# Reordering the Vector and GpSimd programs in the layer-norm phase: earlier tile statistics, earlier residual and bias prefetch, and evictions for every tile

A Trainium2 kernel in raw Bass for eight cores, reviewed for correctness before it was run.

## The reference

~~~python
import numpy as np
import jax
import jax.numpy as jnp
def _softmax(x, axis=-1):
    return jax.nn.softmax(x, axis=axis)
def _gelu(x):
    return jax.nn.gelu(x, approximate=True)
def _silu(x):
    return jax.nn.silu(x)
def _sigmoid(x):
    return jax.nn.sigmoid(x)
def _layernorm(x, axis=-1, eps=1e-5):
    m = jnp.mean(x, axis=axis, keepdims=True)
    v = jnp.var(x, axis=axis, keepdims=True)
    return (x - m) / jnp.sqrt(v + eps)
def _scatter_add(tgt, idx, src, axis=0):
    return tgt.at[idx].add(src)
def _segment_sum(src, seg, n):
    return jax.ops.segment_sum(src, seg, n)
kernel_name = 'mk_seq_preln_d1_jaxref_4096_51372c'
def setup_inputs(seed: int = 0):
    np.random.seed(seed)
    _w = jnp.asarray
    def _L0_attn_setup():
        import jax, jax.numpy as jnp
        import numpy as np
        B, C, L = (64, 512, 4096)
        key = jax.random.key(seed)
        x = jax.random.normal(key, (B, C, L), dtype=jnp.float32)
        return {'x': x}
    _L0_attn_in = _L0_attn_setup()
    def _L0_ffn_setup():
        import jax, jax.numpy as jnp
        import numpy as np
        B, S, DIN, DOUT = (4, 2048, 4096, 4096)
        key = jax.random.key(seed)
        k1, k2, k3 = jax.random.split(key, 3)
        x = jax.random.normal(k1, (B, S, DIN), dtype=jnp.float32)
        bound_w = 1.0 / np.sqrt(DIN)
        weight = jax.random.uniform(k2, (DOUT, DIN), minval=-bound_w, maxval=bound_w, dtype=jnp.float32)
        bias = jax.random.uniform(k3, (DOUT,), minval=-bound_w, maxval=bound_w, dtype=jnp.float32)
        kk = jnp.asarray(1.0, dtype=jnp.float32)
        aa = jnp.asarray(1.0, dtype=jnp.float32)
        return {'x': x, 'weight': weight, 'bias': bias, 'kk': kk, 'aa': aa}
    _L0_ffn_in = _L0_ffn_setup()
    _d = {
        "L0_attn_x": _L0_attn_in["x"],
        "L0_ffn_weight": _L0_ffn_in["weight"],
        "L0_ffn_bias": _L0_ffn_in["bias"],
        "L0_ffn_kk": _L0_ffn_in["kk"],
        "L0_ffn_aa": _L0_ffn_in["aa"],
    }
    _x0 = _d["L0_attn_x"]
    _d["L0_attn_x"] = jax.random.normal(jax.random.fold_in(jax.random.key(seed), 1), (1, 8192, 4096), dtype=_x0.dtype)
    del _x0
    return _d
def reference(L0_attn_x, L0_ffn_weight, L0_ffn_bias, L0_ffn_kk, L0_ffn_aa):
    def _L0_attn_ref(x):
        import jax, jax.numpy as jnp
        import numpy as np
        B, C, L = (64, 512, 4096)
        b, c, l = x.shape
        q = jnp.transpose(x, (2, 0, 1))
        scale = jnp.asarray(c, x.dtype) ** 0.5
        scores = jnp.einsum('lnc,lmc->lnm', q, q) / scale
        prob = jax.nn.softmax(scores, axis=-1)
        msg = jnp.einsum('lnm,lmc->lnc', prob, q)
        return x + jnp.transpose(msg, (1, 2, 0))
    def _L0_ffn_ref(x, weight, bias, kk, aa):
        import jax, jax.numpy as jnp
        import numpy as np
        B, S, DIN, DOUT = (4, 2048, 4096, 4096)
        w_b = aa * jnp.tanh(kk * weight)
        y = jnp.einsum('bsi,oi->bso', x, w_b)
        return y + bias
    x = L0_attn_x
    x = x + _L0_attn_ref(_layernorm(x, axis=-1))
    x = x + _L0_ffn_ref(_layernorm(x, axis=-1), L0_ffn_weight, L0_ffn_bias, L0_ffn_kk, L0_ffn_aa)
    return x
~~~

## The kernel before

This version passed the check below.

~~~python
import contextlib
import numpy as np
import ml_dtypes
import concourse.bass as bass
import concourse.mybir as mybir
from concourse.bass_utils import run_bass_kernel_spmd
F32 = mybir.dt.float32
BF16 = mybir.dt.bfloat16
I32 = mybir.dt.int32
AF = mybir.ActivationFunctionType
ALU = mybir.AluOpType
EPS = 1e-5
NCORES = 8
D = 4096
TOK = 1024
NT = TOK // 128
NO = D // 512
PPB = 16
PW = 1024
NCH = 4
CW = D // NCH
RING = 4
NBANK = 6
NRB = 4
RS_MAGIC = float(0x5F1FFFF9)
RS_A = 2.38924456
RS_C = 0.703952253
RS_B = 3.0 / (RS_C * RS_C)
RS_K = 0.5 * RS_C * RS_C * RS_C
_NC_CACHE = {}
ARRIVAL = [("x", 0), ("w", 1), ("x", 1), ("w", 3), ("x", 2), ("w", 3), ("x", 3), ("w", 3),
           ("x", 4), ("w", 3), ("x", 5), ("w", 8), ("x", 6), ("w", 6), ("x", 7)]
JOIN = [1, 4, 7, 10, 13, 16]
EARLY = 5
JOIN6 = 4
JOIN7 = 9
POOL_TILES = 6
def tensor_order():
    todo = []
    joined = []
    for p in range(PPB + 1):
        for t, j in enumerate(JOIN):
            if j == p:
                todo.append(("T", t))
                todo += [("U", t, 0, q) for q in range(p)]
                joined.append(t)
        if p < PPB:
            todo += [("U", t, 0, p) for t in joined]
    for p in range(PPB):
        for t, j in ((6, JOIN6), (7, JOIN7)):
            if j == p:
                todo.append(("T", t))
                todo += [("U", t, 0, q) for q in range(PPB)]
        todo += [("U", t, 1, p) for t in range(EARLY)]
    for ot in range(1, NO):
        for t in range(EARLY if ot == 1 else 0, NT):
            todo += [("U", t, ot, p) for p in range(PPB)]
    return todo
def build_nc():
    nc = bass.Bass("TRN2", target_bir_lowering=False)
    x_h = nc.dram_tensor("x", [TOK, D], F32, kind="ExternalInput")
    w_h = nc.dram_tensor("wpieces", [NO * PPB * 128, PW], F32, kind="ExternalInput")
    br_h = nc.dram_tensor("biasrow", [1, D], F32, kind="ExternalInput")
    kk_h = nc.dram_tensor("kk", [128, 1], F32, kind="ExternalInput")
    aa_h = nc.dram_tensor("aa", [128, 1], F32, kind="ExternalInput")
    id_h = nc.dram_tensor("ident", [128, 128], BF16, kind="ExternalInput")
    y_h = nc.dram_tensor("y", [TOK, D], F32, kind="ExternalOutput")
    es = contextlib.ExitStack()
    def sb(name, shape, dt):
        return es.enter_context(nc.sbuf_tensor(name, shape, dt))
    h2T = sb("h2T", [128, NT * D], BF16)
    wp = [sb(f"wp{i}", [128, PPB * PW], BF16) for i in range(2)]
    xs = [sb(f"xs{i}", [128, D], F32) for i in range(2)]
    h2b = sb("h2b", [128, D], BF16)
    wr = [sb(f"wr{i}", [128, PW], F32) for i in range(RING)]
    rb = [sb(f"rb{i}", [128, 512], F32) for i in range(NRB)]
    outs = [sb(f"outs{i}", [128, 512], F32) for i in range(NRB)]
    bb = [sb(f"bb{i}", [128, 512], F32) for i in range(2)]
    kk = sb("kk_sb", [128, 1], F32)
    aa = sb("aa_sb", [128, 1], F32)
    aak = sb("aak", [128, 1], F32)
    ident = sb("ident_sb", [128, 128], BF16)
    stats = sb("stats", [128, 48], F32)
    mv = sb("mv", [128, 2], F32)
    sc = sb("sc", [128, 8], F32)
    late = [h2T[:, (4 + 2 * i) * D:(6 + 2 * i) * D].bitcast(F32) for i in range(2)]
    x_of = [xs[0], xs[1], late[0], late[1], xs[0], xs[1], xs[0], xs[1]]
    before = {4: 0, 5: 1, 6: 4, 7: 5}
    cf = [sb(f"cf{i}", [128, 2], F32) for i in range(2)]
    s1a = sb("s1a", [128, NT], F32)
    b1a = sb("b1a", [128, NT], F32)
    acc = [es.enter_context(nc.psum_tensor(f"acc{i}", [128, 512], F32)) for i in range(NBANK)]
    ptr = [es.enter_context(nc.psum_tensor(f"ptr{i}", [128, CW], BF16)) for i in range(2)]
    def sem(name):
        return es.enter_context(nc.semaphore(name))
    s_const = sem("s_const")
    s_x = [[sem(f"s_x{i}_{c}") for c in range(NCH)] for i in range(4)]
    s_w = [sem(f"s_w{i}") for i in range(RING)]
    s_rb = [sem(f"s_rb{i}") for i in range(NRB)]
    s_bb = [sem(f"s_bb{i}") for i in range(2)]
    s_y = [sem(f"s_y{i}") for i in range(NRB)]
    s_z = [sem(f"s_z{i}") for i in range(NRB)]
    s_cf = sem("s_cf")
    s_nA = sem("s_nA")
    s_nP = sem("s_nP")
    s_tr = sem("s_tr")
    s_eA = sem("s_eA")
    s_eD = sem("s_eD")
    s_wt = sem("s_wt")
    s_grp = sem("s_grp")
    s_ev = sem("s_ev")
    todo = tensor_order()
    closed, bank_of, bank_free = [], {}, {}
    free = [(i, 0) for i in range(NBANK)]
    for u in todo:
        if u[0] == "U" and u[3] == 0:
            bank_of[u[1], u[2]], bank_free[u[1], u[2]] = free.pop(0)
        if u[0] == "U" and u[3] == PPB - 1:
            closed.append((u[1], u[2]))
            free.append((bank_of[u[1], u[2]], len(closed)))
    nth = {g: i for i, g in enumerate(closed)}
    last_of = {ot: max(nth[g] for g in closed if g[1] == ot) for ot in range(NO)}
    NG = len(closed)
    def act_chunks(t):
        return (0, 1) if t < POOL_TILES else (0, 1, 2, 3)
    nA, nP = {}, {}
    for t in range(NT):
        for c in range(NCH):
            if c in act_chunks(t):
                nA[t, c] = len(nA) + 1
            else:
                nP[t, c] = len(nP) + 1
    def wait_normalized(eng, t, c):
        if (t, c) in nA:
            eng.wait_ge(s_nA, nA[t, c])
        else:
            eng.wait_ge(s_nP, nP[t, c])
    def wait_transposed(eng, t, c):
        eng.wait_ge(s_eA if c % 2 == 0 else s_eD, 2 * t + c // 2 + 1)
    block = es.enter_context(nc.Block())
    @block.sync
    def _(sync):
        sync.dma_start(ident[:, :], id_h[:, :]).then_inc(s_const, 16)
        sync.dma_start(kk[:, :], kk_h[:, :]).then_inc(s_const, 16)
        sync.dma_start(aa[:, :], aa_h[:, :]).then_inc(s_const, 16)
        def load_x(t):
            for c in range(NCH):
                if t in before:
                    wait_normalized(sync, before[t], c)
                sync.dma_start(x_of[t][:, c * CW:(c + 1) * CW],
                               x_h[t * 128:(t + 1) * 128, c * CW:(c + 1) * CW]).then_inc(s_x[t % 4][c], 16)
        def load_w(w):
            if w >= RING:
                sync.wait_ge(s_wt, w - RING + 1)
            sync.dma_start(wr[w % RING][:, :],
                           w_h[w * 128:(w + 1) * 128, :]).then_inc(s_w[w % RING], 16)
        w = 0
        for kind, n in ARRIVAL:
            if kind == "x":
                load_x(n)
            else:
                for _ in range(n):
                    load_w(w)
                    w += 1
        while w < NO * PPB:
            load_w(w)
            w += 1
        for i in range(NG - NT, NG):
            t, ot = closed[i]
            sync.wait_ge(s_ev, i + 1)
            sync.dma_start(y_h[t * 128:(t + 1) * 128, ot * 512:(ot + 1) * 512],
                           outs[i % NRB][:, :]).then_inc(s_z[i % NRB], 16)
        for i in range(NRB):
            sync.wait_ge(s_y[i], 16 * ((NG - NT) // NRB))
            sync.wait_ge(s_z[i], 16 * (NT // NRB))
    @block.gpsimd
    def _(gpsimd):
        def normalize(t):
            gpsimd.wait_ge(s_cf, t + 1)
            for c in (2, 3):
                if t > 0:
                    gpsimd.wait_ge(s_tr, 4 * (t - 1) + c + 1)
                gpsimd.tensor_scalar(h2b[:, c * CW:(c + 1) * CW], x_of[t][:, c * CW:(c + 1) * CW],
                                     cf[t % 2][:, 0:1], cf[t % 2][:, 1:2],
                                     ALU.mult, ALU.add).then_inc(s_nP, 1)
        def load_bias(ot):
            if ot >= 2:
                gpsimd.wait_ge(s_ev, last_of[ot - 2] + 1)
            gpsimd.dma_start(bb[ot % 2][:, :],
                             bass.AP(br_h, ot * 512, [[0, 128], [1, 512]])).then_inc(s_bb[ot % 2], 16)
        def load_res(i):
            t, ot = closed[i]
            if i >= NRB:
                gpsimd.wait_ge(s_ev, i - NRB + 1)
            gpsimd.dma_start(rb[i % NRB][:, :],
                             x_h[t * 128:(t + 1) * 128, ot * 512:(ot + 1) * 512]).then_inc(s_rb[i % NRB], 16)
        for t in range(POOL_TILES):
            normalize(t)
        load_bias(0)
        load_bias(1)
        for i in range(NRB):
            load_res(i)
        for i in range(NG):
            t, ot = closed[i]
            gpsimd.wait_ge(s_ev, i + 1)
            if i < NG - NT:
                gpsimd.dma_start(y_h[t * 128:(t + 1) * 128, ot * 512:(ot + 1) * 512],
                                 outs[i % NRB][:, :]).then_inc(s_y[i % NRB], 16)
            if i + NRB < NG:
                load_res(i + NRB)
            for o in range(2, NO):
                if last_of[o - 2] == i:
                    load_bias(o)
    @block.vector
    def _(vector):
        def rsqrt(v, y, tmp):
            vector.tensor_scalar(y.bitcast(I32), v.bitcast(I32), -0.5, RS_MAGIC, ALU.mult, ALU.add)
            vector.drain()
            vector.tensor_scalar(tmp, y, y, v, ALU.mult, ALU.mult)
            vector.drain()
            vector.scalar_tensor_tensor(y, tmp, -RS_A, y, ALU.add, ALU.mult)
            vector.drain()
            vector.tensor_scalar(tmp, y, y, v, ALU.mult, ALU.mult)
            vector.drain()
            vector.scalar_tensor_tensor(y, tmp, -RS_B, y, ALU.add, ALU.mult)
            vector.drain()
        def coefficients(t):
            p = t % 2
            for c in range(NCH):
                vector.wait_ge(s_x[t % 4][c], 16 * (t // 4 + 1))
                for j in range(2):
                    k = 2 * c + j
                    vector.bn_stats(stats[:, 6 * k:6 * k + 6], x_of[t][:, 512 * k:512 * (k + 1)])
            vector.drain()
            vector.bn_aggr(mv[:, 0:2], stats[:, 0:48])
            vector.drain()
            mean, var = mv[:, 0:1], mv[:, 1:2]
            v, y, tmp, s6 = sc[:, 0:1], sc[:, 1:2], sc[:, 2:3], sc[:, 3:4]
            s1 = s1a[:, t:t + 1]
            vector.tensor_scalar(v, var, EPS, None, ALU.add)
            vector.drain()
            rsqrt(v, y, tmp)
            vector.tensor_scalar(s1, y, 2.0 * RS_K, 1.0, ALU.mult, ALU.add)
            vector.tensor_scalar(b1a[:, t:t + 1], y, mean, -2.0 * RS_K, ALU.mult, ALU.mult)
            vector.drain()
            vector.tensor_scalar(tmp, var, s1, s1, ALU.mult, ALU.mult)
            vector.drain()
            vector.tensor_scalar(v, tmp, EPS, None, ALU.add)
            vector.drain()
            rsqrt(v, y, tmp)
            if t >= 2:
                for c in range(NCH):
                    wait_normalized(vector, t - 2, c)
            vector.tensor_scalar(cf[p][:, 0:1], y, s1, aak[:, :], ALU.mult, ALU.mult)
            vector.drain()
            vector.tensor_scalar(cf[p][:, 1:2], cf[p][:, 0:1], mean, -1.0,
                                 ALU.mult, ALU.mult).then_inc(s_cf, 1)
        def evict_transposed(t):
            for c in (1, 3):
                vector.wait_ge(s_tr, 4 * t + c + 1)
                vector.tensor_copy(h2T[:, t * D + c * CW:t * D + (c + 1) * CW],
                                   ptr[1][:, :]).then_inc(s_eD, 1)
        def evict(i):
            t, ot = closed[i]
            r, o = rb[i % NRB], outs[i % NRB]
            vector.wait_ge(s_rb[i % NRB], 16 * (i // NRB + 1))
            vector.wait_ge(s_bb[ot % 2], 16 * (ot // 2 + 1))
            vector.scalar_tensor_tensor(r[:, :], r[:, :], s1a[:, t:t + 1], bb[ot % 2][:, :],
                                        ALU.mult, ALU.add)
            vector.drain()
            if i >= NG - NT + NRB:
                vector.wait_ge(s_z[i % NRB], 16 * ((i - NG + NT) // NRB))
            elif i >= NRB:
                vector.wait_ge(s_y[i % NRB], 16 * (i // NRB))
            vector.wait_ge(s_grp, i + 1)
            vector.scalar_tensor_tensor(o[:, :], acc[bank_of[t, ot]][:, :], b1a[:, t:t + 1], r[:, :],
                                        ALU.add, ALU.add).then_inc(s_ev, 1)
        vector.wait_ge(s_const, 48)
        vector.tensor_scalar(aak[:, :], aa[:, :], RS_K, None, ALU.mult)
        done = 0
        for t in range(NT):
            coefficients(t)
            evict_transposed(t)
            if t >= 5:
                upto = next((j for j, u in enumerate(todo) if u == ("T", t + 1)), len(todo))
                n = sum(1 for u in todo[:upto] if u[0] == "U" and u[3] == PPB - 1) if t + 1 < NT else done
                while done < n:
                    evict(done)
                    done += 1
        while done < NG:
            evict(done)
            done += 1
    @block.scalar
    def _(scalar):
        def tanh_piece(w):
            ot, p = divmod(w, PPB)
            if p == 0 and ot >= 2:
                scalar.wait_ge(s_grp, last_of[ot - 2] + 1)
            scalar.wait_ge(s_w[w % RING], 16 * (w // RING + 1))
            scalar.activation(wp[ot % 2][:, p * PW:(p + 1) * PW], wr[w % RING][:, :],
                              AF.Tanh, bias=0.0, scale=kk[:, :]).then_inc(s_wt, 1)
        def normalize(t):
            scalar.wait_ge(s_cf, t + 1)
            for c in act_chunks(t):
                if t > 0:
                    scalar.wait_ge(s_tr, 4 * (t - 1) + c + 1)
                scalar.activation(h2b[:, c * CW:(c + 1) * CW], x_of[t][:, c * CW:(c + 1) * CW],
                                  AF.Identity, bias=cf[t % 2][:, 1:2],
                                  scale=cf[t % 2][:, 0:1]).then_inc(s_nA, 1)
        def evict_transposed(t):
            for c in (0, 2):
                scalar.wait_ge(s_tr, 4 * t + c + 1)
                scalar.copy(h2T[:, t * D + c * CW:t * D + (c + 1) * CW],
                            ptr[0][:, :]).then_inc(s_eA, 1)
        scalar.wait_ge(s_const, 48)
        w = 0
        tile = 0
        for kind, n in ARRIVAL:
            if kind == "w":
                for _ in range(n):
                    tanh_piece(w)
                    w += 1
                normalize(tile)
                evict_transposed(tile)
                tile += 1
        normalize(tile)
        evict_transposed(tile)
        while w < NO * PPB:
            tanh_piece(w)
            w += 1
    @block.tensor
    def _(tensor):
        tensor.wait_ge(s_const, 48)
        for _ in range(60):
            tensor.matmul(acc[0][:, 0:128], ident[:, :], ident[:, :], start=True, stop=True)
        seen_w = 0
        seen_t = set()
        for u in todo:
            if u[0] == "T":
                t = u[1]
                for c in range(NCH):
                    wait_normalized(tensor, t, c)
                    i = 4 * t + c
                    if i >= 2:
                        wait_transposed(tensor, (i - 2) // 4, (i - 2) % 4)
                    for q in range(8):
                        mm = tensor.transpose(ptr[i % 2][:, q * 128:(q + 1) * 128],
                                              h2b[:, c * CW + q * 128:c * CW + (q + 1) * 128], ident[:, :])
                    mm.then_inc(s_tr, 1)
                continue
            _, t, ot, p = u
            if ot * PPB + p >= seen_w:
                seen_w = ot * PPB + p + 1
                tensor.wait_ge(s_wt, seen_w)
            if (t, p // 4) not in seen_t:
                seen_t.add((t, p // 4))
                wait_transposed(tensor, t, p // 4)
            if p == 0 and bank_free[t, ot]:
                tensor.wait_ge(s_ev, bank_free[t, ot])
            for q in range(2):
                k = 2 * p + q
                mm = tensor.matmul(acc[bank_of[t, ot]][:, :],
                                   h2T[:, t * D + k * 128:t * D + (k + 1) * 128],
                                   wp[ot % 2][:, k * 512:(k + 1) * 512],
                                   start=(k == 0), stop=(k == 2 * PPB - 1))
            if p == PPB - 1:
                mm.then_inc(s_grp, 1)
    es.close()
    return nc
def kernel(L0_attn_x, L0_ffn_weight, L0_ffn_bias, L0_ffn_kk, L0_ffn_aa):
    x = np.asarray(L0_attn_x, np.float32).reshape(8192, D)
    W = np.asarray(L0_ffn_weight, np.float32)
    bias = np.asarray(L0_ffn_bias, np.float32)
    kk_v = np.float32(np.asarray(L0_ffn_kk))
    aa_v = np.float32(np.asarray(L0_ffn_aa))
    wpieces = np.ascontiguousarray(
        W.T.reshape(PPB, 2, 128, NO, 512).transpose(3, 0, 2, 1, 4).reshape(NO * PPB * 128, PW))
    biasrow = np.ascontiguousarray(bias.reshape(1, D))
    kk_b = np.full((128, 1), kk_v, np.float32)
    aa_b = np.full((128, 1), aa_v, np.float32)
    ident = np.eye(128, dtype=ml_dtypes.bfloat16)
    if "nc" not in _NC_CACHE:
        _NC_CACHE["nc"] = build_nc()
    nc = _NC_CACHE["nc"]
    in_maps = []
    for c in range(NCORES):
        in_maps.append({
            "x": x[c * TOK:(c + 1) * TOK, :],
            "wpieces": wpieces,
            "biasrow": biasrow,
            "kk": kk_b,
            "aa": aa_b,
            "ident": ident,
        })
    res = run_bass_kernel_spmd(nc, in_maps, core_ids=list(range(NCORES)))
    out = np.concatenate([np.asarray(r["y"]) for r in res.results], axis=0)
    return out.reshape(1, 8192, D).astype(np.float32, copy=False)
~~~

## The change

The change shortens the Vector engine's critical path while token tiles are normalized and transposed. The `bn_stats` work for tile t+1 is split into `statistics` and run before `evict_transposed(t)`, with `mv` doubled so that two tiles can be live. Finished ot=0 groups are drained as soon as the tensor order has closed them, instead of only from tile 5 on. So that those evictions find their data, GpSimd issues the first bias and residual loads after `normalize(3)` rather than after `normalize(5)`.

~~~diff
--- before.py
+++ after.py
@@ -80,9 +80,9 @@
     aa = sb("aa_sb", [128, 1], F32)
     aak = sb("aak", [128, 1], F32)
     ident = sb("ident_sb", [128, 128], BF16)
     stats = sb("stats", [128, 48], F32)
-    mv = sb("mv", [128, 2], F32)
+    mv = [sb(f"mv{i}", [128, 2], F32) for i in range(2)]
     sc = sb("sc", [128, 8], F32)
     late = [h2T[:, (4 + 2 * i) * D:(6 + 2 * i) * D].bitcast(F32) for i in range(2)]
     x_of = [xs[0], xs[1], late[0], late[1], xs[0], xs[1], xs[0], xs[1]]
     before = {4: 0, 5: 1, 6: 4, 7: 5}
@@ -195,12 +195,13 @@
             gpsimd.dma_start(rb[i % NRB][:, :],
                              x_h[t * 128:(t + 1) * 128, ot * 512:(ot + 1) * 512]).then_inc(s_rb[i % NRB], 16)
         for t in range(POOL_TILES):
             normalize(t)
-        load_bias(0)
-        load_bias(1)
-        for i in range(NRB):
-            load_res(i)
+            if t == 3:
+                load_bias(0)
+                load_bias(1)
+                for i in range(NRB):
+                    load_res(i)
         for i in range(NG):
             t, ot = closed[i]
             gpsimd.wait_ge(s_ev, i + 1)
             if i < NG - NT:
@@ -223,19 +224,20 @@
             vector.tensor_scalar(tmp, y, y, v, ALU.mult, ALU.mult)
             vector.drain()
             vector.scalar_tensor_tensor(y, tmp, -RS_B, y, ALU.add, ALU.mult)
             vector.drain()
-        def coefficients(t):
-            p = t % 2
+        def statistics(t):
             for c in range(NCH):
                 vector.wait_ge(s_x[t % 4][c], 16 * (t // 4 + 1))
                 for j in range(2):
                     k = 2 * c + j
                     vector.bn_stats(stats[:, 6 * k:6 * k + 6], x_of[t][:, 512 * k:512 * (k + 1)])
             vector.drain()
-            vector.bn_aggr(mv[:, 0:2], stats[:, 0:48])
-            vector.drain()
-            mean, var = mv[:, 0:1], mv[:, 1:2]
+            vector.bn_aggr(mv[t % 2][:, 0:2], stats[:, 0:48])
+            vector.drain()
+        def coefficients(t):
+            p = t % 2
+            mean, var = mv[p][:, 0:1], mv[p][:, 1:2]
             v, y, tmp, s6 = sc[:, 0:1], sc[:, 1:2], sc[:, 2:3], sc[:, 3:4]
             s1 = s1a[:, t:t + 1]
             vector.tensor_scalar(v, var, EPS, None, ALU.add)
             vector.drain()
@@ -277,17 +279,19 @@
                                         ALU.add, ALU.add).then_inc(s_ev, 1)
         vector.wait_ge(s_const, 48)
         vector.tensor_scalar(aak[:, :], aa[:, :], RS_K, None, ALU.mult)
         done = 0
+        statistics(0)
         for t in range(NT):
             coefficients(t)
+            if t + 1 < NT:
+                statistics(t + 1)
             evict_transposed(t)
-            if t >= 5:
-                upto = next((j for j, u in enumerate(todo) if u == ("T", t + 1)), len(todo))
-                n = sum(1 for u in todo[:upto] if u[0] == "U" and u[3] == PPB - 1) if t + 1 < NT else done
-                while done < n:
-                    evict(done)
-                    done += 1
+            upto = next((j for j, u in enumerate(todo) if u == ("T", t + 1)), 0)
+            n = sum(1 for u in todo[:upto] if u[0] == "U" and u[3] == PPB - 1)
+            while done < n:
+                evict(done)
+                done += 1
         while done < NG:
             evict(done)
             done += 1
     @block.scalar
~~~

## The check

The check is the build for the chip, then a run in the instruction-level simulator with its race detector on. The run must end, and the outputs must be finite and agree with the reference within bounds. The ways it can end:

A. it passes
B. a data race: two accesses to the same memory (SBUF, PSUM or DRAM) that nothing orders, a PSUM bank conflict among them
C. a semaphore race: a wait that different increments can meet, or an increment or clear that is not ordered with a wait and can change what the wait sees
D. deadlock or hang: instructions wait on each other for ever, whether the build finds the cycle, the simulator stops, or the run times out
E. NaN or inf turns up in an output or on the way
F. wrong values: finite, but they differ from the reference by more than the check allows
G. a read of memory that was never written or still holds another tile's data, or an access out of bounds
H. the build refuses the kernel: no space, an operand or instruction that the hardware rules do not allow, or a check of the builder such as low-precision accumulation
I. the chip stops the program with an error

## The review, before the run

**Most at risk: the new early evictions against GpSimd's program order.** The old code evicted only under `if t >= 5`. The new code computes `n` for every t from the position of `("T", t + 1)` in `todo`.

- For t = 0..3, n is 0, because no group has reached p = 15 before T1..T4.
- For t = 4, T5 joins at p = 16 (`JOIN[5] = 16`). By then the p = 15 pass has appended `U(t,0,15)` for tiles 0..4.
- So n = 5, and Vector runs `evict(0)` to `evict(4)` inside iteration t = 4, before `coefficients(5)`.

**What these five evictions need.** Each waits on `s_rb[i % NRB]` for `16 * (i // NRB + 1)`, with NRB = 4.

- `evict(0..3)` need 16 on s_rb[0..3]. The moved block `if t == 3: ... load_res(i)` supplies those four loads.
- `evict(4)` needs 32 on `s_rb[0]`, which is `load_res(4)`. It also needs `s_y[0] >= 16`, the store of group 0.
- Both are issued only at i = 0 of GpSimd's `for i in range(NG)` loop, which follows `normalize(4)` and `normalize(5)`.

`normalize(5)` begins with `gpsimd.wait_ge(s_cf, t + 1)`, that is `s_cf >= 6`. The sixth increment comes from `coefficients(5)`, which sits behind `evict(4)` in Vector's stream.

The cycle is: Vector at `evict(4)` waits for `load_res(4)`. GpSimd cannot issue it before `normalize(5)`, which waits for `coefficients(5)`, which is behind `evict(4)`.

No other engine breaks the cycle:
- ACT finishes tanh pieces 13..20 and stops in `normalize(5)` on the same `s_cf`.
- PE stops at T5 in `wait_normalized`.
- Sync stops at w = 25, which needs `s_wt >= 22` while only 21 pieces are done.

In the old order the first eviction followed `coefficients(5)`, so GpSimd always reached its loop.

**Can Vector reach that point?** Yes.
- `statistics(1)` and `statistics(2)` need x1 and x2, loaded with no unmet wait.
- `statistics(3)` needs x3 behind w4..w6 (`s_wt >= 3`). That needs ACT's evict of tile 0, chunks 0 and 2, and nothing from Vector's evict of that tile.
- `statistics(4)` needs `s_wt >= 6` and tile 0 normalized. ACT's tile 1 evict needs tr(1,2), hence Vector's `evict_transposed(0)`, already done.
- `statistics(5)` needs `s_wt >= 9` and tile 1 normalized, both satisfied by earlier iterations.
- Groups 0..4 close once `s_wt` reaches 16 and tile 4 is transposed. Neither needs `coefficients(5)`, so `evict(0..3)` complete.

**mv and stats.** `mv[t % 2]` is written by `statistics(t)` and read by `coefficients(t)` after a drain. Its slot was last read by `coefficients(t-2)`, with many drains between. `stats` is rewritten only after the drain behind `bn_aggr`. Safe.

**x buffers.** Reloads of `xs` still wait for `wait_normalized(before[t])`. That implies `s_cf` for the old tile, so its statistics are finished. The `late` aliases on h2T tiles 4..7 are overwritten only after tiles 2 and 3 are normalized. Safe.

**cf and sc.** The wait on tile t-2 before writing `cf[p]` is unchanged. `sc` is reused only behind drains. Safe.

**PSUM.** Bank assignment and `bank_free` waits are unchanged. Early eviction only reads a bank after `s_grp`. Safe.

**Semaphores.** Each x slot's second load follows the wait on the first. rb and bb loads are gated by `s_ev`. No ambiguous wait was found.

**Numerics, shapes, space.** The arithmetic is the same, and one extra [128, 2] tensor is negligible.

The place that deserves the least trust is the t = 4 eviction of five groups against four prefetched residual slots, with the fifth load behind `normalize(5)`.

A 2%, B 2%, C 1%, D 93%, E 0.5%, F 0.5%, G 0.5%, H 0.5%, I 0%.

Forecast: D

## The result

The version deadlocked.

~~~text
DeadlockException: Deadlock detected!
simulate(): machine quiescent with 5 timeline(s) still parked — deadlock:
  core 0 I-135: parked on SemWait { wait: SyncWait { sync_type: semaphore, id: 141, ant_name: Some("s_wt"), wait_mode: sem_ge_imm, wait_value: Some(22), wait_reg: None }, receive_overhead_ns: 0 }
  core 0 I-1629: parked on SemWait { wait: SyncWait { sync_type: semaphore, id: 135, ant_name: Some("s_cf"), wait_mode: sem_ge_imm, wait_value: Some(6), wait_reg: None }, receive_overhead_ns: 4 }
  core 0 I-2341: parked on SemWait { wait: SyncWait { sync_type: semaphore, id: 136, ant_name: Some("s_nA"), wait_mode: sem_ge_imm, wait_value: Some(11), wait_reg: None }, receive_overhead_ns: 12 }
  core 0 I-404: parked on SemWait { wait: SyncWait { sync_type: semaphore, id: 135, ant_name: Some("s_cf"), wait_mode: sem_ge_imm, wait_value: Some(6), wait_reg: None }, receive_overhead_ns: 8 }
  core 0 I-971: parked on SemWait { wait: SyncWait { sync_type: semaphore, id: 121, ant_name: Some("s_rb0"), wait_mode: sem_ge_imm, wait_value: Some(32), wait_reg: None }, receive_overhead_ns: 11 }
  Core 0: PL waits for DVE, DVE waits for PL.
  Core 0: PL is stuck at I-404 (EventSemaphore, just before kernel.py:183): s_cf (Sem135) is 5 and must be >= 6. DVE I-1013 (TensorScalarPtr, kernel.py:258) would add 1, but comes 42 instructions after I-971, where DVE is stuck; 2 more instructions would add to it.
  Core 0: DVE is stuck at I-971 (EventSemaphore, just before kernel.py:270): s_rb0 (Sem121) is 16 and must be >= 32. PL I-412 (DMACopy, kernel.py:195) would add 16, but comes 8 instructions after I-404, where PL is stuck; 14 more instructions would add to it.
  Core 0: PE is stuck at I-2341 (EventSemaphore, just before kernel.py:351): s_nA (Sem136) is 10 and must be >= 11. ACT I-1631 (Activation, kernel.py:311) would add 1, but comes 2 instructions after I-1629, where ACT is stuck; 9 more instructions would add to it.
  Core 0: ACT is stuck at I-1629 (EventSemaphore, just before kernel.py:311): s_cf (Sem135) is 5 and must be >= 6. DVE I-1013 (TensorScalarPtr, kernel.py:258) would add 1, but comes 42 instructions after I-971, where DVE is stuck; 2 more instructions would add to it.
  Core 0: SP is stuck at I-135 (EventSemaphore, just before kernel.py:155): s_wt (Sem141) is 21 and must be >= 22. ACT I-1639 (Activation, kernel.py:304) would add 1, but comes 10 instructions after I-1629, where ACT is stuck; 106 more instructions would add to it.
~~~

## The repair

A later version passed the same check. Against the failing version:

~~~diff
--- before.py
+++ after.py
@@ -288,6 +288,8 @@
             evict_transposed(t)
             upto = next((j for j, u in enumerate(todo) if u == ("T", t + 1)), 0)
             n = sum(1 for u in todo[:upto] if u[0] == "U" and u[3] == PPB - 1)
+            if t + 1 < POOL_TILES:
+                n = min(n, NRB)
             while done < n:
                 evict(done)
                 done += 1
~~~

## Why

The fault is an ordering conflict between two engine programs that the change rewrote together. On Vector, the guard `if t >= 5:` is gone, so evictions may run in any trip of `for t in range(NT)` in which `n` exceeds `done`. On GpSimd, the prefetch block moved under `if t == 3:`, but it still loads only `NRB` = 4 residual tiles.

**The count.** `upto` is the position of `("T", t + 1)` in `todo`. In trip t = 4 that is `("T", 5)`, which enters at p = 16 because `JOIN` ends in 16. The p = 15 pass has already appended the last unit of the ot = 0 groups of tiles 0 to 4, so n = 5. For t = 0 to 3 no group has closed, so n = 0. The t = 4 trip therefore runs `evict(0)` to `evict(4)`.

**Order on Vector.** The sequence is `coefficients(4)`, `statistics(5)`, `evict_transposed(4)`, `evict(0)` to `evict(4)`, then `coefficients(5)`. `evict(4)` waits for `16 * (i // NRB + 1)` = 32 on s_rb0.

**Order on GpSimd.** The sequence is `normalize(3)`, the prefetch of residuals 0 to 3, `normalize(4)`, `normalize(5)`, then the loop over groups. Its trip i = 0 stores group 0 and issues `load_res(4)`, the second increment of s_rb0.

**The cycle.** Vector, at `evict(4)`, waits for `load_res(4)`, which lies after `normalize(5)` in GpSimd's program. GpSimd, at `normalize(5)`, waits for `s_cf >= 6`, whose sixth increment is in `coefficients(5)`, after `evict(4)` in Vector's program.

The message agrees. It gives "s_rb0 (Sem121) is 16 and must be >= 32" for DVE and "s_cf (Sem135) is 5 and must be >= 6" for PL, and sums it up as "PL waits for DVE, DVE waits for PL." A wait for 32 on s_rb0 occurs only at i = 4.

The other three parked engines are consequences. ACT waits for the same s_cf in `normalize(5)`. PE waits for `s_nA` 11, the first ScalarE chunk of tile 5. SP waits for `s_wt` 22, with 21 tanh pieces done before ACT's `normalize(5)`.

**The repair.** `if t + 1 < POOL_TILES:` with `n = min(n, NRB)` caps n at 4 while GpSimd still has a `normalize` ahead of its group loop. It changes anything only at t = 4.

From GpSimd, `evict(0)` to `evict(3)` need only the prefetched residuals and bias, and they have no `s_y` wait, because that wait starts at `i >= NRB`. `evict(4)` moves to trip t = 5, after `coefficients(5)` has raised s_cf to 6. GpSimd can then pass `normalize(5)`, store group 0 and issue `load_res(4)`.

This is a cure: the cap removes one edge of the cycle, and no wait is dropped or weakened. `evict(4)` has a second wait, `s_y[0] >= 16`, whose store also sits behind `normalize(5)`. The cap moves that one too.

**What has no part in it.** The doubled `mv`, the split into `statistics` and `coefficients`, and the new default of 0 in `upto` stay in the passing version. The prefetch move to t = 3 also stays. By the code it is needed, because without it `evict(0)` would wait for a load behind `normalize(5)` (not run).

**Not settled.** No run shows whether other cures would pass, such as five or more residual slots, or a `load_res(4)` and group 0 store placed before `normalize(5)`. Nothing shown gives the speed of any version.

## On a chip

The hang is real and not a quirk of the checker: both waits are explicit `wait_ge` calls in two in-order engine programs, and each needs an increment that sits behind the other. The Trainium skill's page "Debugging Trainium Hangs" lists unsatisfiable semaphore waits as a cause of kernel hangs and says that an execute which outlives its limit is reported as `NRT_TIMEOUT` or as status 1204; no chip run is shown.

## The review in hindsight

The review was right in both letter and cause. The deciding step was turning `upto` into a number for t = 4, which gave five evictions against four prefetched residuals.

It then looked for the fifth load in GpSimd's program: `load_res(4)` is "issued only at i = 0 of GpSimd's `for i in range(NG)` loop, which follows `normalize(4)` and `normalize(5)`". Setting that beside "the sixth increment comes from `coefficients(5)`, which sits behind `evict(4)`" closed the cycle.

It also showed that Vector actually reaches that trip, and it predicted the parked states of SP (`s_wt >= 22` with 21 done), ACT and PE, which the tool reported. Its clearance of `mv`, `stats`, the x buffers and the banks agrees with the passing version, which keeps those lines unchanged.

## What to carry to other kernels

When a change moves consumers earlier in one engine's program, count how many items they now take in that trip and compare the count with what the producer has issued by the same point in its own program. A prefetch of N slots covers items 0 to N-1 only. Item N needs a refill, and often a store to free its output slot, so find where those stand and what the producer must wait for before reaching them. If that wait is met only by a later line of the consumer's program, the two engines deadlock; the repair here capped the early work at the prefetched count until the consumer's program had passed the increment that the producer's last `s_cf` wait needs.
